# A change to a kernel

A Trainium2 kernel in raw Bass. Each change is traced through the code before it is run; then its result is given, and at the end why.

## The inputs

The reference program's inputs, by name, type and shape:

~~~text
L0_attn_x: float32 [1, 2048, 128]
L0_attn_qkv_w: float32 [128, 384]
L0_attn_qkv_b: float32 [384]
L0_attn_out_w: float32 [128, 128]
L0_attn_out_b: float32 [128]
L0_attn_g_attn: float32 [128]
L0_attn_b_attn: float32 [128]
L0_attn_g1: float32 [128]
L0_attn_b1: float32 [128]
L0_attn_g2: float32 [128]
L0_attn_b2: float32 [128]
L0_attn_w_ctx: float32 [128, 128]
L0_attn_w_x: float32 [128, 128]
L0_attn_b_inl: float32 [128]
L0_attn_ff_w1: float32 [128, 512]
L0_attn_ff_b1: float32 [512]
L0_attn_ff_w2: float32 [512, 128]
L0_attn_ff_b2: float32 [128]
L0_ffn_ln1_w: float32 [128]
L0_ffn_ln1_b: float32 [128]
L0_ffn_ln2_w: float32 [128]
L0_ffn_ln2_b: float32 [128]
L0_ffn_attn_gate_w: float32 [128, 8]
L0_ffn_q_w: float32 [8, 128, 128]
L0_ffn_q_b: float32 [8, 128]
L0_ffn_k_w: float32 [128, 128]
L0_ffn_k_b: float32 [128]
L0_ffn_v_w: float32 [128, 128]
L0_ffn_v_b: float32 [128]
L0_ffn_o_w: float32 [8, 128, 128]
L0_ffn_o_b: float32 [8, 128]
L0_ffn_rel_table: float32 [129, 128]
L0_ffn_ff_gate_w: float32 [128, 16]
L0_ffn_ff_w1: float32 [16, 128, 64]
L0_ffn_ff_b1: float32 [16, 64]
L0_ffn_ff_w2: float32 [16, 64, 128]
L0_ffn_ff_b2: float32 [16, 128]
L0_c: float32 [1, 128]
L0_wmod: float32 [128, 768]
L1_attn_W_attn: float32 [128, 384]
L1_attn_b_attn: float32 [384]
L1_attn_W_proj: float32 [128, 128]
L1_attn_b_proj: float32 [128]
L1_ffn_gate_kernel: float32 [128, 8]
L1_ffn_w0: float32 [8, 128, 512]
L1_ffn_w1: float32 [8, 128, 512]
L1_ffn_wo: float32 [8, 512, 128]
L1_c: float32 [1, 128]
L1_wmod: float32 [128, 768]
~~~

## The kernel

This version passes the check below. Parts that the changes do not touch are left out, as marked.

~~~python
from contextlib import ExitStack
import numpy as np
import concourse.bass as bass
from concourse import mybir
F32 = mybir.dt.float32
BF16 = mybir.dt.bfloat16
F32R = mybir.dt.float32r
U32 = mybir.dt.uint32
ALU = mybir.AluOpType
ACT = mybir.ActivationFunctionType
AX = mybir.AxisListType
class Semaphores:
    def __init__(self, nc):
        self.nc, self.taken = nc, []
    def of(self, tag):
        def make(name):
            self.taken.append(self.nc.alloc_semaphore(name=tag + name))
# ... lines 18 to 23 left out
P = 128; S = 2048; H = 16; HD = 8
QB = 512
# ... lines 26 to 34 stand in the diff
HALF = 64
NEG = -3.0e38
# ... lines 37 to 42 stand in the diff
CHUNKS = [(n, c) for n in range(N_PAIR) for c in chunk_order(n)]
CHUNK_NO = {x: k for k, x in enumerate(CHUNKS)}
# ... lines 45 to 48 left out
UNITS = [(n, c, t) for n, c in CHUNKS for t in range(4*c+4)]
LAST_UNIT = {x[:2]: e for e, x in enumerate(UNITS)}
PAIR_ENDS = {LAST_UNIT[CHUNKS[4*n+3]]: n for n in range(N_PAIR)}
PIECES_A_PAIR = len(PIECES)//N_PAIR
def unit_cols(e):
    _, c, t = UNITS[e]
    f = max(0, P*(t-4*c))
# ... lines 56 to 62 stand in the diff
    piece = turn = 0
    while True:
# ... lines 65 to 70 left out
        if turn in split: offers.append((max(pe, room+HOP, split[turn]+HOP, rows.get(turn-2, 0)), 0, "turn"))
# ... lines 72 to 82 left out
        start, _, kind = min((o for o in offers if o[0] <= soonest+NEAR_ENOUGH), key=lambda o: o[1])
# ... lines 84 to 92 left out
        elif kind == "turn":
# ... lines 94 to 97 left out
            moves.append((vector, "rows", turn))
            tensor_order.append(("turn", turn)); turn += 1
# ... lines 100 to 106 stand in the diff
            summed.append(pe)
            tensor_order.append(("pv", p))
# ... lines 109 to 127 left out
RING_ORDER = [x for x in TENSOR_ORDER if x[0] in ("piece", "turn")]
RING_NO = {x: j for j, x in enumerate(RING_ORDER)}
# ... lines 130 to 146 stand in the diff
            sp.dma_start(self.kb[at, 0, :], self.k_const(h)).then_inc(self.s_const, 16)
# ... lines 148 to 172 stand in the diff
        sb = lambda n, s, d=F32: ctx.enter_context(nc.sbuf_tensor(tag+n, s, d))
        sem = c.semaphores.of(tag)
        ps = lambda n, s, d=F32: ctx.enter_context(nc.psum_tensor(tag+n, s, d))
        qb, kb = head_rows.qb, head_rows.kb
# ... lines 177 to 180 left out
        zeros = sb("zeros", [P, QB], BF16)
# ... lines 182 to 184 left out
        strips = sb("strips", [P, 2, S]); sums = sb("sums", [P, NB, 2, SEGMENT])
        total = sb("total", [P, 2, SEGMENT]); inverse = sb("inverse", [P, 2, SEGMENT])
        normed = sb("normed", [P, 2, QB]); bias = sb("bias", [P, 1])
        p1 = ps("p1", [P, P1_BANKS, QB])
        s2 = ps("s2", [P, 2, 2, QB])
# ... lines 190 to 193 left out
        s_scores = sem("scores_ready"); s_exp = sem("probs_ready"); s_pv = sem("pv_done"); s_copy = sem("out_copied")
        s_out = [sem(f"out_stored{i}") for i in range(2)]
        s_back = [sem(f"out_back{b}") for b in range(NB)]
        s_total = sem("sums_added"); s_inv = sem("inverse_ready"); s_both = sem("strips_added")
        s_wide = sem("inverse_wide"); s_norm = sem("divided"); s_proj = sem("projected"); s_ctx = sem("ctx_written"); s_dst = sem("dst_written")
        s_bias_ps = sem("bias_product"); s_bias = sem("bias_ready")
        block = ctx.enter_context(nc.Block())
        def head(h): return slice(HALF*h, HALF*h+HALF)
# ... lines 202 to 210 stand in the diff
                sp.wait_ge(s_free, RING_NO["turn", k]+1)
                for h in range(2):
                    sp.dma_start(qb[HALF*h+MROW:HALF*h+MROW+2, n%3, b*QB:(b+1)*QB], turned[8*h:8*h+8, k%2, :]).then_inc(s_rows[k%2], 16)
            def store(k):
                n, b = CHUNKS[k]
                sp.wait_ge(s_copy, k+1)
                sp.dma_start(o_dram[n, :, b*QB:(b+1)*QB], o_sb[:, k%2, :]).then_inc(s_out[k%2], 16)
            def bring_back(b):
# ... lines 219 to 232 stand in the diff
        @block.gpsimd
        def _(pool):
            pool.memset(nothing[:], 0.0).then_inc(s_zero, 1)
            pool.wait_ge(s_zero, 1)
            pool.memset(zeros[:], 0.0).then_inc(s_zero, 1)
            for k in range(len(CHUNKS)):
                pool.wait_ge(s_nm, k+1)
                if k >= 2: pool.wait_ge(s_item, RING_NO["turn", k-2]+1)
# ... lines 241 to 279 left out
            def finish(j):
                cols = slice(FINAL[j]*QB, (FINAL[j]+1)*QB)
                dve.wait_ge(s_proj, j+1)
                dve.tensor_scalar(ctx_out[:, cols], p1[:, 2, :], bias[:, 0:1], None, ALU.add).then_inc(s_ctx, 1)
                dve.wait_ge(s_ctx, j+1)
                dve.scalar_tensor_tensor(out=dst[:, cols], in0=ctx_out[:, cols], scalar=gain, in1=base[:, cols],
                                         op0=ALU.mult, op1=ALU.add).then_inc(s_dst, 1)
# ... lines 287 to 303 left out
        def _(pe):
# ... lines 305 to 317 left out
            def turn(k, at):
                pe.wait_ge(s_split, 2*k+2)
                room(at)
                pe.transpose(p1[:, at%P1_BANKS, :].bitcast(BF16)[0:16, 0:P], split[:, k%2, :, :, :].rearrange("p h a t -> p (h a t)"), c.ident_bf[:, :]).then_inc(s_item, 1)
# ... lines 322 to 334 left out
            def pv(p):
# ... lines 336 to 342 left out
                for e in (2*p, 2*p+1):
                    t = UNITS[e][2]
                    f, w = unit_cols(e)
                    for h in range(2):
                        strip = 64*h+32*(t%2)
                        mm = pe.matmul(acc[strip:strip+HD+1, f:QB], vb[:, 2*n+h, t, :], probs[:, e%N_PROBS, h, 0:w],
                                       start=(t == 0 or (t == 1 and b > 0)), stop=(t >= 4*b+2), skip_group_check=True)
                mm.then_inc(s_pv, 1)
            def widen(j):
                if j == 0: pe.wait_ge(s_free, N_RING)
                pe.wait_ge(s_inv, j+1)
                if j >= 2: pe.wait_ge(s_norm, j-1)
# ... lines 355 to 360 stand in the diff
                pe.matmul(p1[:, 2, :], weights[:, :], normed[:, j%2, :], start=True, stop=True).then_inc(s_proj, 1)
            pe.matmul(p1[:, 2, 0:1], weights[:, :], v_bias, start=True, stop=True).then_inc(s_bias_ps, 1)
            pe.wait_ge(s_zero, 2)
            pe.matmul(acc[:, :], zeros[:, 0:P], zeros[:, :], start=True, stop=True)
            for kind, x in TENSOR_ORDER:
# ... lines 366 to 369 left out
                if kind == "pv" and 2*x+1 in AFTER:
                    for step, j in AFTER[2*x+1]:
# ... lines 372 to 378 stand in the diff
def layer_norms(nc, tag, c, norms):
    with ExitStack() as ctx:
# ... lines 381 to 464 stand in the diff
        sem = c.semaphores.of(tag)
        full = sb("full", [P, 2, QB], F32)
        rest = sb("rest", [P, 2, QB], F32)
        parts = {k: sb("part_" + k, [P, 2, S], BF16) for k in "hml"}
        qk_ps = ctx.enter_context(nc.psum_tensor(tag + "qk_ps", [P, 2, QB], F32))
        v_ps = ctx.enter_context(nc.psum_tensor(tag + "v_ps", [P, 2, QB], F32))
        s_qk = sem("qk_ready"); s_full = sem("full_ready"); s_high = sem("high_ready"); s_rest = sem("rest_ready")
        s_mid = sem("mid_ready"); s_low = sem("low_ready"); s_v = sem("v_ready"); s_vcopy = sem("v_copied"); s_ones = sem("ones_ready")
        units = [(w, b) for b in range(NB) for w in range(2)]
        block = ctx.enter_context(nc.Block())
# ... lines 475 to 514 left out
        def _(pool):
            pool.memset(vb[:, :, :, HD:HD + 1], 1.0).then_inc(s_ones, 1)
            for i, (w, b) in enumerate(units):
                cols = slice(b * QB, (b + 1) * QB)
                pool.wait_ge(s_mid, i + 1)
                if i: pool.wait_ge(s_low, i)
                pool.tensor_tensor(parts["l"][:, w, cols], rest[:, i % 2, :], parts["m"][:, w, cols],
                                   ALU.subtract).then_inc(s_low, 1)
        @block.sync
        def _(sp):
# ... lines 525 to 539 stand in the diff
        sb = lambda n, s: ctx.enter_context(nc.sbuf_tensor(tag + n, s, F32))
        sem = c.semaphores.of(tag)
        drive = sb("drive", [P, S])
        change = sb("change", [P, 2, QB])
        u_ps = ctx.enter_context(nc.psum_tensor(tag + "u_ps", [P, NB, QB], F32))
        v_ps = ctx.enter_context(nc.psum_tensor(tag + "v_ps", [P, NB, QB], F32))
        s_drive_ps = sem("drive_product"); s_zero = sem("v_zeroed")
        s_pre = sem("before_tanh"); s_u = sem("u_ready"); s_change = sem("change_ready"); s_v = sem("v_ready"); s_xs = sem("xs_ready")
        block = ctx.enter_context(nc.Block())
# ... lines 549 to 560 left out
        def _(act):
            for b in range(NB):
                act.wait_ge(s_drive_ps, b + 1)
                act.activation(drive[:, b * QB:(b + 1) * QB], u_ps[:, b, :], ACT.Identity, bias=bias).then_inc(s_xs, 1)
            with act.Fori(0, STEPS) as n:
                for b in range(NB):
                    act.wait_ge(s_pre, n * NB + b + 1)
                    act.activation(u_ps[:, b, :], u_ps[:, b, :], ACT.Tanh).then_inc(s_u, 1)
# ... lines 569 to 585 left out
def gelu_ffn(nc, tag, c, src, w1, b1, w2, b2, base, gain, x):
    F = 4
    with ExitStack() as ctx:
        sb = lambda n, s: ctx.enter_context(nc.sbuf_tensor(tag + n, s, F32))
        sem = c.semaphores.of(tag)
# ... lines 591 to 593 left out
        o_ps = ctx.enter_context(nc.psum_tensor(tag + "o_ps", [P, 2, QB], F32))
        s_h = sem("h_ready"); s_g = sem("gelu_ready"); s_o = sem("o_ready"); s_total = sem("total_ready"); s_x = sem("x_ready")
        block = ctx.enter_context(nc.Block())
# ... lines 597 to 613 left out
        def _(act):
            for b in range(NB):
                if b >= 2: act.wait_ge(s_o, b - 1)
                for f in range(F):
                    act.wait_ge(s_h, F * b + f + 1)
                    act.activation(hidden[:, b % 2 * F + f, :], h_ps[:, f, :], ACT.Gelu, bias=b1(f)).then_inc(s_g, 1)
# ... lines 620 to 629 left out
def top2_gates(nc, tag, c, src, gate_w, n_experts, rows, rows_bf=None, in_parts=False, token_gates=None):
# ... lines 631 to 633 left out
    with ExitStack() as ctx:
        sb = lambda n, s, d=F32: ctx.enter_context(nc.sbuf_tensor(tag + n, s, d))
        sem = c.semaphores.of(tag)
# ... lines 637 to 649 left out
        s_token = sem("token_rows_ready"); s_turn = sem("turned"); s_rows = sem("rows_ready")
        block = ctx.enter_context(nc.Block())
# ... lines 652 to 663 left out
        def _(act):
            act.wait_ge(s_gap, 1)
            act.activation(ratio[:, :], gap[:, :], ACT.Exp).then_inc(s_ratio, 1)
            for b in range(NB):
                act.wait_ge(s_turn, b + 1)
                if rows_bf is not None: act.activation(rows_bf[:, b * QB:(b + 1) * QB], turn_ps[0:R, b % 2, :], ACT.Copy)
                act.activation(rows[:, b * QB:(b + 1) * QB], turn_ps[0:R, b % 2, :], ACT.Copy).then_inc(s_rows, 1)
        @block.vector
        def _(dve):
# ... lines 673 to 706 left out
            if in_parts:
# ... lines 708 to 711 left out
                for k in range(2):
                    dve.tensor_copy(token[:, :, k * E:(k + 1) * E], part[:, k, :, :])
                dve.tensor_tensor(token[:, :, 2 * E:3 * E], rest[:, :, :], part[:, 1, :, :], ALU.subtract).then_inc(s_token, 1)
# ... lines 715 to 721 stand in the diff
        v_ps = ctx.enter_context(nc.psum_tensor(tag + "v_ps", [P, 2, QB], F32))
        s_k = sem("k_ready"); s_copy = sem("k_copied"); s_v = sem("v_ready"); s_vcopy = sem("v_copied"); s_side = sem("sides_ready")
        block = ctx.enter_context(nc.Block())
        @block.tensor
        def _(pe):
            for b in range(NB):
                if b >= 2: pe.wait_ge(s_copy, b - 1)
                pe.matmul(k_ps[:, b % 2, :], k_w, src[:, b * QB:(b + 1) * QB], start=True, stop=True).then_inc(s_k, 1)
                if b >= 2: pe.wait_ge(s_vcopy, b - 1)
                for k in range(4):
                    t = 4 * b + k
                    mm = pe.matmul(v_ps[:, b % 2, k * D:(k + 1) * D], src[:, t * P:(t + 1) * P], v_w, start=True, stop=True)
                mm.then_inc(s_v, 1)
        @block.scalar
        def _(act):
            for b in range(NB):
                act.wait_ge(s_k, b + 1)
# ... lines 739 to 744 stand in the diff
                dve.wait_ge(s_v, b + 1)
                dve.tensor_tensor(values[:, 4 * b:4 * b + 4, :], v_ps[:, b % 2, :].rearrange("p (t d) -> p t d", t=4),
# ... lines 747 to 752 stand in the diff
        sem = c.semaphores.of(tag)
        all_q = sb("all_q", [P, 2, QB])
        q_ps = ctx.enter_context(nc.psum_tensor(tag + "q_ps", [P, 2, QB], F32))
        mask_ps = ctx.enter_context(nc.psum_tensor(tag + "mask_ps", [P, 4, QB], F32))
        s_q = sem("q_ready"); s_copy = sem("q_copied"); s_mask = sem("masks_ready"); s_pick = sem("picked")
        units = [(b, e) for b in range(NB) for e in range(EA)]
# ... lines 759 to 764 stand in the diff
                pe.matmul(q_ps[:, i % 2, :], q_w[:, e, :], src[:, cols], start=True, stop=True).then_inc(s_q, 1)
                if i >= 2: pe.wait_ge(s_pick, 2 * (i - 1))
                for k in range(2):
                    mm = pe.matmul(mask_ps[:, i % 2 * 2 + k, :], c.pick_bf[0:32, EA * (1 + k) + e, :], rows_bf[:, cols], start=True, stop=True)
                mm.then_inc(s_mask, 1)
        @block.scalar
        def _(act):
            for i, (b, e) in enumerate(units):
                act.wait_ge(s_q, i + 1)
                if i >= 2: act.wait_ge(s_pick, 2 * (i - 1))
                act.activation(all_q[:, i % 2, :], q_ps[:, i % 2, :], ACT.Identity, scale=float(D) ** -0.5, bias=q_bias(e)).then_inc(s_copy, 1)
# ... lines 776 to 787 left out
NEAR = 64
WINDOW = P + 2 * NEAR
def moa_near_bias(nc, tag, c, rel, queries, near, band_dram):
    W = 2 * P
# ... lines 792 to 794 left out
        sb = lambda n, s: ctx.enter_context(nc.sbuf_tensor(tag + n, s, F32))
        sem = c.semaphores.of(tag)
# ... lines 797 to 803 left out
        block = ctx.enter_context(nc.Block())
        @block.tensor
        def _(pe):
            for t in range(TILES):
                if t >= 4: pe.wait_ge(s_copy, t - 3)
                pe.matmul(band_ps[:, t % 4, 0:W], queries[:, t // NT, t % NT * P:(t % NT + 1) * P], rel,
                          start=True, stop=True).then_inc(s_band, 1)
        @block.scalar
        def _(act):
            for t in range(TILES):
                act.wait_ge(s_band, t + 1)
                if t % 4 == 0 and t >= 8:
                    act.wait_ge(s_store[t // 4 - 2], 16)
                    act.wait_ge(s_far, t - 4)
                act.activation(band[:, t // 4 % 2, t % 4, :], band_ps[:, t % 4, 0:W], ACT.Copy).then_inc(s_copy, 1)
        @block.sync
        def _(sp):
            def load(b):
                sp.wait_ge(s_store[b], 16)
                for half in range(2):
                    at = 4 * b * P * W + ((W - 1) * NEAR + P if half else P - NEAR)
                    src = bass.AP(band_dram.tensor, at, [[W - 1, NEAR], [P * W, 4], [1, P + NEAR]])
                    sp.dma_start(near[NEAR * half:NEAR * (half + 1), 4 * b:4 * b + 4, NEAR * half:NEAR * half + P + NEAR],
                                 src).then_inc(s_near[b], 16)
# ... lines 828 to 833 left out
        def _(pool):
            pool.memset(near[0:NEAR, :, P + NEAR:WINDOW], 0.0).then_inc(s_zero, 1)
            pool.wait_ge(s_zero, 1)
            pool.memset(near[NEAR:P, :, 0:NEAR], 0.0).then_inc(s_zero, 1)
            pool.wait_ge(s_zero, 2)
# ... lines 839 to 846 left out
        def _(dve):
            for t in range(TILES):
                dve.wait_ge(s_copy, t + 1)
                dve.tensor_copy(far[:, t, :], band[:, t // 4 % 2, t % 4, 0:W:W - 1]).then_inc(s_far, 1)
                if t >= 8 and t % 4 == 3: side(dve, t // 4 - 2)
            side(dve, BATCHES - 2)
            side(dve, BATCHES - 1)
# ... lines 854 to 857 left out
        sb = lambda n, s, d=F32: ctx.enter_context(nc.sbuf_tensor(tag + n, s, d))
        sem = c.semaphores.of(tag)
        ps = lambda n, s: ctx.enter_context(nc.psum_tensor(tag + n, s, F32))
# ... lines 861 to 863 left out
        sums = sb("sums", [P, 2, C]); total = sb("total", [P, 2]); weight = sb("weight", [P, 2])
        s_ps = ps("s_ps", [P, C, QB]); turn_ps = ps("turn_ps", [P, 2, QB]); acc = ps("acc", [P, 2, QB])
        s_scores = sem("scores_ready"); s_max = sem("piece_maxima"); s_neg = sem("negmax_ready"); s_exp = sem("probs_ready")
# ... lines 867 to 869 left out
        block = ctx.enter_context(nc.Block())
# ... lines 871 to 887 left out
            def turn(i, k):
                pe.wait_ge(s_scaled, C * i + k + 1)
                if k >= 2: pe.wait_ge(s_copy_v, 2 * i + k - 1)
                elif i: pe.wait_ge(s_copy_a, 2 * (i - 1) + k + 1)
                for j in range(4):
                    mm = pe.transpose(turn_ps[:, k % 2, j * P:(j + 1) * P], probs[:, i % 2, k * QB + j * P:k * QB + (j + 1) * P], c.ident[:, :])
                mm.then_inc(s_turn, 1)
# ... lines 895 to 961 left out
        sb = lambda n, s: ctx.enter_context(nc.sbuf_tensor(tag + n, s, F32))
        sem = c.semaphores.of(tag)
        routed = sb("routed", [P, 2, QB])
        mask_ps = ctx.enter_context(nc.psum_tensor(tag + "mask_ps", [P, 4, QB], F32))
# ... lines 966 to 968 left out
        block = ctx.enter_context(nc.Block())
# ... lines 970 to 987 left out
        def finish(dve, b):
            dve.wait_ge(s_used, EA * (b + 1))
            dve.tensor_tensor(dst[:, b * QB:(b + 1) * QB], base[:, b * QB:(b + 1) * QB], o_ps[:, b % 2, :], ALU.add).then_inc(s_dst, 1)
# ... lines 991 to 1004 left out
        sb = lambda n, s: ctx.enter_context(nc.sbuf_tensor(tag + n, s, F32))
        sem = c.semaphores.of(tag)
# ... lines 1007 to 1013 left out
        block = ctx.enter_context(nc.Block())
# ... lines 1015 to 1033 left out
        def _(act):
            for i, (b, e) in enumerate(units):
                act.wait_ge(s_h, i + 1)
                if i >= 2: act.wait_ge(s_gated, i - 1)
                act.activation(hidden[:, i % 2, :], h_ps[:, i % 2, :], ACT.Relu, bias=b1(e)).then_inc(s_relu, 1)
        def finish(dve, b):
            cols = slice(b * QB, (b + 1) * QB)
            dve.wait_ge(s_used, PAIRS * (b + 1))
            dve.tensor_tensor(total[:, b % 2, :], base[:, cols], o_ps[:, b % 2, :], ALU.add).then_inc(s_total, 1)
            dve.wait_ge(s_total, b + 1)
            dve.scalar_tensor_tensor(out=x[:, cols], in0=total[:, b % 2, :], scalar=gain, in1=x[:, cols],
                                     op0=ALU.mult, op1=ALU.add).then_inc(s_x, 1)
        @block.vector
        def _(dve):
            for i, (b, e) in enumerate(units):
                dve.wait_ge(s_relu, i + 1)
                dve.wait_ge(s_g, i + 1)
                if i >= 2: dve.wait_ge(s_used, i - 1)
                dve.tensor_tensor(gated[:, i % 2, :], hidden[:, i % 2, :], g_ps[:, i % 2, :], ALU.mult).then_inc(s_gated, 1)
                if e == 1 and b: finish(dve, b - 1)
            finish(dve, NB - 1)
# ... lines 1055 to 1058 left out
        sb = lambda n, s, d=F32: ctx.enter_context(nc.sbuf_tensor(tag + n, s, d))
        sem = c.semaphores.of(tag)
        ps = lambda n, s: ctx.enter_context(nc.psum_tensor(tag + n, s, F32))
# ... lines 1062 to 1076 left out
        block = ctx.enter_context(nc.Block())
# ... lines 1078 to 1082 left out
            def load(e, u):
                one = lambda a: a[bass.ds(e, 1)]
                sp.dma_start(w_sb[:, u, 0, :], one(w0).rearrange("e d f -> (e d) f")).then_inc(s_load[u], 16)
                sp.dma_start(w_sb[:, u, 1, :], one(w1).rearrange("e d f -> (e d) f")).then_inc(s_load[u], 16)
                sp.dma_start(gates[:, u, :], one(rows_dram).rearrange("e s -> (e s)").partition_broadcast(P)).then_inc(s_load[u], 16)
                sp.dma_start(wo_sb[:, u, :, :], one(wo).rearrange("e (f p) d -> (e p) f d", p=P)).then_inc(s_load[u], 16)
# ... lines 1089 to 1199 left out
    at, n = {}, 0
    for name in VECTORS:
        at[name] = n
# ... lines 1203 to 1216 left out
        self.ident, self.averages, self.ones = cut["ident"], cut["averages"], cut["ones"]
        self.spread_heads = cut["spread_heads"]
        self.counting, self.eps, self.one = cut["counting"], cut["eps"], cut["one"]
        self.pick_pair = cut["pick_pair"].rearrange("p (k m) -> p k m", m=P)
        self.ident_bf, self.ones_bf = cut["ident_bf"], cut["ones_bf"]
        self.ident_halves, self.mask_q, self.mask_k = (cut[n].rearrange("p (a m) -> p a m", a=2) for n in ("ident_halves", "mask_q", "mask_k"))
        self.pick_bf = cut["pick_bf"].rearrange("p (k m) -> p k m", m=P)
def modulation(nc, c, modulations, vectors, at, weights):
    with ExitStack() as ctx:
        sem = c.semaphores.of("mod_")
        silu = ctx.enter_context(nc.sbuf_tensor("mod_silu", [P, 2], F32))
        sign = ctx.enter_context(nc.sbuf_tensor("mod_sign", [P, 2, 2], F32))
        size = ctx.enter_context(nc.sbuf_tensor("mod_size", [P, 2, 2], F32))
        mod_ps = ctx.enter_context(nc.psum_tensor("mod_ps", [P, 2, 6], F32))
        s_silu = sem("silu_ready"); s_mod = sem("product"); s_step = sem("step")
        block = ctx.enter_context(nc.Block())
        @block.scalar
        def _(act):
            act.activation(silu[:, :], vectors[:, at["L0_c"]:at["L1_c"] + 1], ACT.Silu).then_inc(s_silu, 1)
        @block.tensor
        def _(pe):
            pe.wait_ge(s_silu, 1)
            for layer in range(2):
                for i in range(6):
                    mm = pe.matmul(mod_ps[:, layer, i:i + 1], weights[:, layer, i * P:(i + 1) * P], silu[:, layer:layer + 1],
                                   start=True, stop=True)
            mm.then_inc(s_mod, 1)
# ... lines 1244 to 1257 left out
def adaln_kernel(nc, ins, out):
    at, n_vec = vector_columns()
    with ExitStack() as ctx:
        sb = lambda n, s, d=F32: ctx.enter_context(nc.sbuf_tensor(n, s, d))
        dram = lambda n, s, d=F32: nc.dram_tensor(n, s, d, kind="Internal").ap()
        x = sb("x", [P, S])
        vectors = sb("vectors", [P, n_vec])
# ... lines 1265 to 1267 left out
        w_qkv = sb("w_qkv", [P, 2, 3 * D])
        w_out = sb("w_out", [P, 2, D])
        w_ctx = sb("w_ctx", [P, D]); w_x = sb("w_x", [P, D])
        ff_w1 = sb("ff_w1", [P, 4 * P]); ff_w2 = sb("ff_w2", [P, 4, D])
        modulations = sb("modulations", [P, 2, 6]); gate_w1 = sb("gate_w1", [P, 8]); pick_segment = sb("pick_segment", [P, QB // SEGMENT, P])
# ... lines 1273 to 1279 stand in the diff
        def vec(name, k=0): return vectors[:, at[name] + k:at[name] + k + 1]
        def mod(layer, i): return modulations[:, layer, i:i + 1]
        def start_loads(sp, loads, signal):
            for dst, src in loads: sp.dma_start(dst, src).then_inc(signal, 16)
        first = [(vectors[:, :], ins["vectors"]), (w_mod[:, 0, :], ins["L0_wmod"]), (w_mod[:, 1, :], ins["L1_wmod"]),
# ... lines 1285 to 1292 left out
            def _(sp):
                start_loads(sp, first, s_load)
                start_loads(sp, later, s_later)
                sp.wait_ge(s_load, 16 * len(first))
# ... lines 1297 to 1299 left out
                def _(sp):
                    sp.wait_ge(signal, 16 * len(loads))
# ... lines 1302 to 1305 left out
                def _(sp):
                    sp.dma_start(out, t).then_inc(s_store, 16)
                    sp.wait_ge(s_store, 16)
        def causal_attention(layer, src, q_bias, k_bias, v_bias, out_bias, ctx_out, gain, base, dst):
            with ExitStack() as own:
                vb = own.enter_context(nc.sbuf_tensor(f"vb{layer}", [P, H, NT, HD + 1], F32))
                qb = own.enter_context(nc.sbuf_tensor(f"qb{layer}", [P, 3, S], BF16))
                kb = own.enter_context(nc.sbuf_tensor(f"kb{layer}", [P, 3, S], BF16))
                sem = c.semaphores.of(f"rows{layer}_")
                s_stored = [sem(f"block_stored{b}") for b in range(NB)]
                consts_of = lambda name: (lambda n: ins[name].bitcast(BF16)[n]) if layer else (lambda n: ins[name].bitcast(BF16))
                head_rows = HeadRows(qb, kb, q_rows, k_rows, consts_of(f"q_const{layer}"), consts_of(f"k_const{layer}"), not layer, s_stored, sem)
                qkv(nc, f"qkv{layer}_", c, src, w_qkv[:, layer, :], q_bias, k_bias, vb, q_rows, k_rows, head_rows, s_stored)
                attention(nc, f"att{layer}_", c, head_rows, vb, o_dram, w_out[:, layer, :], v_bias, out_bias, ctx_out, gain, base, dst, pick_segment)
        with ExitStack() as own:
            t = lambda n: own.enter_context(nc.sbuf_tensor(n, [P, S], F32))
            h, normed, attended = t("h0"), t("normed0"), t("attended0")
            layer_norms(nc, "ln0_", c, [(x, h, mod(0, 1), mod(0, 0)), (h, normed, vec("g_attn"), vec("b_attn"))])
# ... lines 1324 to 1330 left out
        with ExitStack() as own:
# ... lines 1332 to 1335 left out
            with ExitStack() as inner:
# ... lines 1337 to 1342 left out
                with nc.Block() as block:
# ... lines 1344 to 1346 left out
                    def _(pool):
                        pool.memset(o_b[:, :], 0.0).then_inc(s_z, 1)
                    @block.sync
                    def _(sp):
                        sp.wait_ge(s_z, 1)
                        loads[:] = [(gate_w[:, :], ins["L0_ffn_attn_gate_w"]), (q_w[:, :, :], ins["L0_ffn_q_w"].rearrange("e d h -> d e h")),
# ... lines 1353 to 1357 left out
                                 *((moe_b2[16 * k:16 * k + 16, :], ins["L0_ffn_ff_b2"]) for k in range(3)), (moe_gate[:, :], ins["L0_ffn_ff_gate_w"])]
                        start_loads(sp, loads, s_w)
# ... lines 1360 to 1371 stand in the diff
                    moa_near_bias(nc, "near_", c, rel[:, :], queries, near, band_dram)
                    moa_attention(nc, "moa_", c, keys, values, queries, near, token_gates, queries)
# ... lines 1374 to 1442 left out
    rel = np.asarray(inputs["L0_ffn_rel_table"])
# ... lines 1444 to 1451 left out
    ins = {n: nc.dram_tensor("in_" + n, a.shape, mybir.dt.from_np(a.dtype), kind="ExternalInput").ap() for n, a in arrays.items()}
# ... lines 1453 to 1456 left out
~~~

## The check

Each version is built for the chip and then run in the instruction-level simulator with its race detector on. The run must end, and the outputs must be finite and agree with the reference within bounds. A version can fail by a data race, a semaphore race, a deadlock, NaN or inf, wrong values, a read of memory that it has not written, or a refusal by the build. The simulator fills memory that was never written with NaN and refuses most reads of bytes that still belong to an earlier tile.

## Change 1, to the kernel above

~~~diff
--- before.py
+++ after.py
@@ -26,9 +26,8 @@
 NT = S//P
 NB = S // QB
 N_PAIR = H//2
-PLACES_Q = {"h": (0, 1, 3), "m": (3, 1, 2), "l": (5, 1, 1)}
-PLACES_K = {"h": (1, 2, 3), "m": (2, 2, 2), "l": (0, 1, 1)}
-STORES_A_BLOCK = 12
+STORES_A_BLOCK = 6
+FIRST_RANGES = [(0, 1), (1, 2), (2, 4)]
 NROW = 48
 CROWS = 16
 MROW = 52
@@ -37,6 +36,7 @@
 P1_BANKS = 3
 SEGMENT = 64
 BACK_LOADS = 4
+WARMERS = 10
 N_PROBS = 6
 def chunk_order(n):
     return [0, 1, 2, 3] if n == 0 else [3, 2, 1, 0]
@@ -56,7 +56,7 @@
     return f, QB-f
 def order_of_work():
     HOP, NEAR_ENOUGH, LANDING = 200, 150, 4000
-    moves = [(0.0, "load", n) for n in range(3)]
+    moves = [(5000.0+16000*n+3000*part, "load", (n, part)) for n in (1, 2) for part in range(4)]
     pe = vector = scalar = 0.0
     freed, split, rows, scored, exps, summed, copied, due = [], {}, {}, [], [], [], {}, []
     tensor_order, scalar_order = [], []
@@ -100,7 +100,7 @@
         elif kind == "scores":
             pe = start+0.48*unit_cols(e)[1]+30+120*(unit_cols(e)[0] > 0)
             scored.append(pe)
-            if e in PAIR_ENDS and PAIR_ENDS[e]+3 < N_PAIR: moves.append((pe, "load", PAIR_ENDS[e]+3))
+            if e in PAIR_ENDS and PAIR_ENDS[e]+3 < N_PAIR: moves += [(pe+3000*part, "load", (PAIR_ENDS[e]+3, part)) for part in range(4)]
             tensor_order.append(("scores", e))
         else:
             pe = start+1.667*unit_cols(2*p)[1]+200
@@ -130,17 +130,17 @@
 N_RING = len(RING_ORDER)
 FINAL = chunk_order(N_PAIR-1)
 END = [LAST_UNIT[N_PAIR-1, b] for b in FINAL]
-AFTER = {END[0]+8: [("widen", 0)], END[0]+10: [("project", 0)], END[1]+6: [("widen", 1)], END[2]: [("project", 1)]}
+AFTER = {END[1]: [("widen", 0)], END[1]+4: [("project", 0)], END[2]: [("widen", 1)], END[3]: [("project", 1)]}
 class HeadRows:
     def __init__(self, qb, kb, q_rows, k_rows, q_const, k_const, same_constants, s_stored, sem):
         self.qb, self.kb, self.q_rows, self.k_rows = qb, kb, q_rows, k_rows
         self.q_const, self.k_const, self.same = q_const, k_const, same_constants
         self.s_stored = s_stored
         self.s_const = sem("first_constants_loaded")
-        self.s_first = [sem(f"first_pair_loaded{b}") for b in range(NB)]
+        self.s_first = [sem(f"first_pair_loaded{i}") for i in range(len(FIRST_RANGES))]
         self.s_load = [sem(f"pair_loaded{u}") for u in range(3)]
         self.n_const = 16*(4+4*same_constants)
-        self.n_load = 16*(8-2*same_constants)
+        self.n_load = 16*(16-2*same_constants)
     def load_first_constants(self, sp):
         for h in range(2):
             at = slice(HALF*h+NROW, HALF*h+HALF)
@@ -148,25 +148,32 @@
             sp.dma_start(self.qb[at, 0, :], self.q_const(h)).then_inc(self.s_const, 16)
             if self.same:
                 for u in (1, 2): sp.dma_start(self.kb[at, u, :], self.k_const(h)).then_inc(self.s_const, 16)
-    def load_first(self, sp, b):
-        cols = slice(b*QB, (b+1)*QB)
-        sp.wait_ge(self.s_stored[b], 16*STORES_A_BLOCK)
+    def copies(self, h, n, u, cols):
+        head, width = 2*n+h, cols.stop-cols.start
+        q, k = self.q_rows[head], self.k_rows[head]
+        at = lambda dst, g, many: dst[HALF*h+HD*g:HALF*h+HD*(g+many), u, cols]
+        flat = lambda rows: rows.rearrange("g r s -> (g r) s")[:, cols]
+        again = lambda rows, many: rows[:, cols].unsqueeze(0).to_broadcast([many, HD, width])
+        keys = [(at(self.kb, 0, 3), flat(k)), (at(self.kb, 3, 2), flat(k[0:2])), (at(self.kb, 5, 1), k[0][:, cols])]
+        queries = [(at(self.qb, 0, 3), again(q[0], 3)), (at(self.qb, 3, 2), again(q[1], 2)), (at(self.qb, 5, 1), q[2][:, cols])]
+        return keys, queries
+    def load_first(self, sp, r):
+        first, last = FIRST_RANGES[r]
+        for b in range(first, last): sp.wait_ge(self.s_stored[b], 16*STORES_A_BLOCK)
         for h in range(2):
-            for dst, rows in ((self.kb, self.k_rows), (self.qb, self.q_rows)):
-                sp.dma_start(dst[HALF*h:HALF*h+NROW, 0, cols], rows[h].rearrange("g r s -> (g r) s")[:, cols]).then_inc(self.s_first[b], 16)
-    def load(self, sp, n):
-        u = n%3
-        for h in range(2):
-            at = slice(HALF*h, HALF*h+NROW)
-            const = slice(HALF*h+NROW, HALF*h+HALF)
-            for dst, rows in ((self.kb, self.k_rows), (self.qb, self.q_rows)):
-                sp.dma_start(dst[at, u, :], rows[2*n+h].rearrange("g r s -> (g r) s")).then_inc(self.s_load[u], 16)
-            sp.dma_start(self.qb[const, u, :], self.q_const(2*n+h)).then_inc(self.s_load[u], 16)
-            if not self.same: sp.dma_start(self.kb[const, u, :], self.k_const(2*n+h)).then_inc(self.s_load[u], 16)
+            for rows in self.copies(h, 0, 0, slice(first*QB, last*QB)):
+                for dst, src in rows: sp.dma_start(dst, src).then_inc(self.s_first[r], 16)
+    def load(self, sp, n, part):
+        u, h = n%3, part//2
+        const = slice(HALF*h+NROW, HALF*h+HALF)
+        for dst, src in self.copies(h, n, u, slice(0, S))[part%2]: sp.dma_start(dst, src).then_inc(self.s_load[u], 16)
+        if part%2: sp.dma_start(self.qb[const, u, :], self.q_const(2*n+h)).then_inc(self.s_load[u], 16)
+        elif not self.same: sp.dma_start(self.kb[const, u, :], self.k_const(2*n+h)).then_inc(self.s_load[u], 16)
     def await_chunk(self, pe, n, b):
         if n == 0:
             if b == 0: pe.wait_ge(self.s_const, self.n_const)
-            pe.wait_ge(self.s_first[b], 64)
+            r = min(b, 2)
+            if b < 3: pe.wait_ge(self.s_first[r], 16*12)
         elif b == chunk_order(n)[0]: pe.wait_ge(self.s_load[n%3], self.n_load*(n//3+(n%3 > 0)))
 def attention(nc, tag, c, head_rows, vb, o_dram, weights, v_bias, out_bias, ctx_out, gain, base, dst, pick_segment):
     with ExitStack() as ctx:
@@ -202,9 +209,9 @@
         def copies(k, parity): return (k-parity)//2+1
         @block.sync
         def _(sp):
-            def load(n):
-                if n >= 3: sp.wait_ge(s_scores, LAST_UNIT[CHUNKS[4*(n-3)+3]]+1)
-                head_rows.load(sp, n)
+            def load(n, part):
+                if n >= 3 and part == 0: sp.wait_ge(s_scores, LAST_UNIT[CHUNKS[4*(n-3)+3]]+1)
+                head_rows.load(sp, n, part)
             def max_rows(k):
                 n, b = CHUNKS[k]
                 if k >= 2: sp.wait_ge(s_rows[k%2], 32*(k//2))
@@ -219,14 +226,12 @@
                 k = CHUNK_NO[N_PAIR-1, b]
                 cols = slice(b*QB, (b+1)*QB)
                 for parity in range(2): sp.wait_ge(s_out[parity], 16*copies(k, parity))
-                for half in range(2):
-                    parts = o_dram.rearrange("n (h r) s -> (n h) r s", h=2)[:, 32*half:32*half+HD+1, cols]
-                    sp.dma_start(strips[:, half, cols], parts[:, 0:HD, :]).then_inc(s_back[b], 16)
-                    sp.dma_start(sums[:, b, half, :], parts[:, HD, :].rearrange("h (j s) -> h j s", s=SEGMENT)).then_inc(s_back[b], 16)
-            head_rows.load_first(sp, NB-1)
+                parts = [o_dram.rearrange("n (h r) s -> (n h) r s", h=2)[:, 32*half:32*half+HD+1, cols] for half in range(2)]
+                for half in range(2): sp.dma_start(sums[:, b, half, :], parts[half][:, HD, :].rearrange("h (j s) -> h j s", s=SEGMENT)).then_inc(s_back[b], 16)
+                for half in range(2): sp.dma_start(strips[:, half, cols], parts[half][:, 0:HD, :]).then_inc(s_back[b], 16)
+            for k in (1, 2): head_rows.load_first(sp, k)
             for kind, x in MOVE_ORDER:
-                if kind == "load":
-                    if x: load(x)
+                if kind == "load": load(*x)
                 elif kind == "rows": max_rows(x)
                 elif kind == "store": store(x)
                 else: bring_back(x)
@@ -355,6 +360,8 @@
                 for k in range(QB//SEGMENT):
                     mm = pe.matmul(p1[:, j%2, SEGMENT*k:SEGMENT*(k+1)], pick_segment[:, k, :], inverse[:, j%2, :], start=True, stop=True)
                 mm.then_inc(s_wide, 1)
+            def warm():
+                for _ in range(WARMERS): pe.matmul(s2[:, 0, 0, :], zeros[:, 0:P], zeros[:, :], start=True, stop=True)
             def project(j):
                 pe.wait_ge(s_norm, j+1)
                 if j: pe.wait_ge(s_ctx, j)
@@ -372,7 +379,9 @@
                         if step == "widen": widen(j)
                         else: project(j)
             for j in range(2, NB):
+                warm()
                 widen(j)
+                warm()
                 project(j)
 D = P
 EPS = 1e-5
@@ -381,84 +390,82 @@
         sb = lambda n, s: ctx.enter_context(nc.sbuf_tensor(tag + n, s, F32))
         ps = lambda n, s: ctx.enter_context(nc.psum_tensor(tag + n, s, F32))
         sem = c.semaphores.of(tag)
-        centred = sb("centred", [P, 4, QB])
-        squares = sb("squares", [P, 2, QB])
+        stats = sb("stats", [P, 2, 4, 6])
+        moments = sb("moments", [P, 2, 4, 2])
         deviation = sb("deviation", [P, 2, 4])
         rstd = sb("rstd", [P, 2, 4])
-        diagonal = sb("diagonal", [P, 2, QB])
-        scaled = sb("scaled", [P, 2, QB])
-        mean_ps = ps("mean_ps", [P, 2, QB])
-        var_ps = ps("var_ps", [P, 2, QB])
-        bcast_ps = ps("bcast_ps", [P, 2, QB])
-        s_mean = sem("mean_ready"); s_cent = sem("centred"); s_sq = sem("squared"); s_var = sem("var_ready")
-        s_dev = sem("deviation_ready"); s_rstd = sem("rstd_ready"); s_diag = sem("diagonal_ready")
-        s_bc = sem("rstd_broadcast"); s_mul = sem("scaled"); s_out = sem("normed")
+        shift = sb("shift", [P, 2, 4])
+        tokens = sb("tokens", [P, 2, QB])
+        token_ps = ps("token_ps", [P, 2, QB])
+        back_ps = ps("back_ps", [P, 2, QB])
+        s_token = sem("tokens_turned"); s_stats = sem("stats_ready"); s_moments = sem("moments_ready")
+        s_dev = sem("deviation_ready"); s_rstd = sem("rstd_ready"); s_shift = sem("shift_ready")
+        s_norm = sem("tokens_normed"); s_back = sem("turned_back"); s_out = sem("normed")
         n_all = NB * len(norms)
         at = lambda i: (norms[i // NB], slice(i % NB * QB, (i % NB + 1) * QB))
         block = ctx.enter_context(nc.Block())
         @block.tensor
         def _(pe):
-            for t in range(n_all + 2):
-                if t < n_all:
-                    i = t
-                    (src, _, _, _), cols = at(i)
-                    if i >= NB: pe.wait_ge(s_out, i - NB + 1)
-                    if i >= 2: pe.wait_ge(s_cent, i - 1)
-                    pe.matmul(mean_ps[:, i % 2, :], c.averages[:, :], src[:, cols], start=True, stop=True).then_inc(s_mean, 1)
-                if 1 <= t <= n_all:
-                    i = t - 1
-                    pe.wait_ge(s_sq, i + 1)
-                    if i >= 2: pe.wait_ge(s_dev, i - 1)
-                    for k in range(4):
-                        mm = pe.matmul(var_ps[:, i % 2, k:k + 1], squares[:, i % 2, k * P:(k + 1) * P],
-                                       c.averages[:, 0:1], start=True, stop=True)
-                    mm.then_inc(s_var, 1)
-                if t >= 2:
-                    i = t - 2
-                    pe.wait_ge(s_diag, i + 1)
-                    if i >= 2: pe.wait_ge(s_mul, i - 1)
-                    pe.matmul(bcast_ps[:, i % 2, :], c.ones[:, :], diagonal[:, i % 2, :], start=True, stop=True).then_inc(s_bc, 1)
+            def turn(i):
+                (src, _, _, _), cols = at(i)
+                if i >= NB: pe.wait_ge(s_out, i - NB + 1)
+                if i >= 2: pe.wait_ge(s_norm, i - 1)
+                for k in range(4):
+                    mm = pe.transpose(token_ps[:, i % 2, k * P:(k + 1) * P], src[:, cols.start + k * P:cols.start + (k + 1) * P], c.ident[:, :])
+                mm.then_inc(s_token, 1)
+            def turn_back(i):
+                pe.wait_ge(s_norm, i + 1)
+                if i >= 2: pe.wait_ge(s_out, i - 1)
+                for k in range(4):
+                    mm = pe.transpose(back_ps[:, i % 2, k * P:(k + 1) * P], tokens[:, i % 2, k * P:(k + 1) * P], c.ident[:, :])
+                mm.then_inc(s_back, 1)
+            for t in range(n_all + 1):
+                if t < n_all: turn(t)
+                if t: turn_back(t - 1)
         @block.vector
         def _(dve):
-            for t in range(n_all + 2):
-                if t < n_all:
-                    i = t
-                    (src, _, _, _), cols = at(i)
-                    dve.wait_ge(s_mean, i + 1)
-                    if i >= 4: dve.wait_ge(s_sq, i - 3)
-                    dve.tensor_tensor(centred[:, i % 4, :], src[:, cols], mean_ps[:, i % 2, :], ALU.subtract).then_inc(s_cent, 1)
-                if 1 <= t <= n_all:
-                    i = t - 1
-                    dve.wait_ge(s_dev, i + 1)
-                    dve.reciprocal(rstd[:, i % 2, :], deviation[:, i % 2, :]).then_inc(s_rstd, 1)
-                    dve.wait_ge(s_rstd, i + 1)
-                    if i >= 2: dve.wait_ge(s_bc, i - 1)
-                    for k in range(4):
-                        ins = dve.tensor_scalar(diagonal[:, i % 2, k * P:(k + 1) * P], c.ident[:, :],
-                                                rstd[:, i % 2, k:k + 1], None, ALU.mult)
-                    ins.then_inc(s_diag, 1)
-                if t >= 2:
-                    i = t - 2
-                    dve.wait_ge(s_bc, i + 1)
-                    if i >= 2: dve.wait_ge(s_out, i - 1)
-                    dve.tensor_tensor(scaled[:, i % 2, :], centred[:, i % 4, :], bcast_ps[:, i % 2, :], ALU.mult).then_inc(s_mul, 1)
+            def statistics(i):
+                dve.wait_ge(s_token, i + 1)
+                for k in range(4):
+                    ins = dve.bn_stats(stats[:, i % 2, k, :], token_ps[:, i % 2, k * P:(k + 1) * P])
+                ins.then_inc(s_stats, 1)
+                dve.wait_ge(s_stats, i + 1)
+                if i >= 2: dve.wait_ge(s_dev, i - 1)
+                for k in range(4):
+                    ins = dve.bn_aggr(moments[:, i % 2, k, :], stats[:, i % 2, k, :])
+                ins.then_inc(s_moments, 1)
+            def inverse(i):
+                dve.wait_ge(s_dev, i + 1)
+                if i >= 2: dve.wait_ge(s_norm, i - 1)
+                dve.reciprocal(rstd[:, i % 2, :], deviation[:, i % 2, :]).then_inc(s_rstd, 1)
+                dve.wait_ge(s_rstd, i + 1)
+                dve.scalar_tensor_tensor(out=shift[:, i % 2, :], in0=moments[:, i % 2, :, 0], scalar=-1.0, in1=rstd[:, i % 2, :],
+                                         op0=ALU.mult, op1=ALU.mult).then_inc(s_shift, 1)
+            for i in range(n_all):
+                statistics(i)
+                inverse(i)
         @block.scalar
         def _(act):
-            for t in range(n_all + 2):
+            def deviations(i):
+                act.wait_ge(s_moments, i + 1)
+                if i >= 2: act.wait_ge(s_rstd, i - 1)
+                act.activation(deviation[:, i % 2, :], moments[:, i % 2, :, 1], ACT.Sqrt, bias=c.eps).then_inc(s_dev, 1)
+            def normalise(i):
+                act.wait_ge(s_shift, i + 1)
+                if i >= 2: act.wait_ge(s_back, i - 1)
+                for k in range(4):
+                    ins = act.activation(tokens[:, i % 2, k * P:(k + 1) * P], token_ps[:, i % 2, k * P:(k + 1) * P], ACT.Identity,
+                                         scale=rstd[:, i % 2, k:k + 1], bias=shift[:, i % 2, k:k + 1])
+                ins.then_inc(s_norm, 1)
+            def finish(i):
+                (_, dst, scale, bias), cols = at(i)
+                act.wait_ge(s_back, i + 1)
+                act.activation(dst[:, cols], back_ps[:, i % 2, :], ACT.Identity, scale=scale, bias=bias).then_inc(s_out, 1)
+            for t in range(n_all + 1):
                 if t < n_all:
-                    i = t
-                    act.wait_ge(s_cent, i + 1)
-                    if i >= 2: act.wait_ge(s_var, i - 1)
-                    act.activation(squares[:, i % 2, :], centred[:, i % 4, :], ACT.Square).then_inc(s_sq, 1)
-                if 1 <= t <= n_all:
-                    i = t - 1
-                    act.wait_ge(s_var, i + 1)
-                    act.activation(deviation[:, i % 2, :], var_ps[:, i % 2, 0:4], ACT.Sqrt, bias=c.eps).then_inc(s_dev, 1)
-                if t >= 2:
-                    i = t - 2
-                    (_, dst, scale, bias), cols = at(i)
-                    act.wait_ge(s_mul, i + 1)
-                    act.activation(dst[:, cols], scaled[:, i % 2, :], ACT.Identity, scale=scale, bias=bias).then_inc(s_out, 1)
+                    deviations(t)
+                    normalise(t)
+                if t: finish(t - 1)
 def qkv(nc, tag, c, src, weights, q_bias, k_bias, vb, q_rows, k_rows, head_rows, s_stored):
     with ExitStack() as ctx:
         sb = lambda n, s, d: ctx.enter_context(nc.sbuf_tensor(tag + n, s, d))
@@ -525,15 +532,12 @@
             head_rows.load_first_constants(sp)
             for b in range(NB):
                 cols = slice(b * QB, (b + 1) * QB)
-                for w, (rows, places) in enumerate(((q_rows, PLACES_Q), (k_rows, PLACES_K))):
+                for w, rows in enumerate((q_rows, k_rows)):
                     i = 2 * b + w
-                    for kind, s in (("h", s_high), ("m", s_mid), ("l", s_low)):
+                    for g, (kind, s) in enumerate((("h", s_high), ("m", s_mid), ("l", s_low))):
                         sp.wait_ge(s, i + 1)
-                        first, step, count = places[kind]
-                        part = parts[kind][:, w, cols]
-                        for g in range(first, first + step * count, step):
-                            sp.dma_start(rows[:, g, :, cols], part).then_inc(s_stored[b], 16)
-                if b: head_rows.load_first(sp, b - 1)
+                        sp.dma_start(rows[:, g, :, cols], parts[kind][:, w, cols]).then_inc(s_stored[b], 16)
+                if b == 1: head_rows.load_first(sp, 0)
 def liquid(nc, tag, c, ctx_in, w_ctx, w_x, bias, xs, x2, dst):
     STEPS = 8
     with ExitStack() as ctx:
@@ -715,7 +719,7 @@
             else:
                 dve.tensor_tensor(token[:, :, 0:E], weighed[:, 0, :, :], weighed[:, 1, :, :], ALU.add).then_inc(s_token, 1)
 EA = 8
-def moa_keys(nc, tag, c, src, k_w, k_bias, v_w, v_bias, rel, keys, values):
+def moa_keys(nc, tag, c, src, k_w, k_bias, v_w, v_bias, rel, keys, values, q_bias, scaled_q_bias):
     with ExitStack() as ctx:
         sem = c.semaphores.of(tag)
         k_ps = ctx.enter_context(nc.psum_tensor(tag + "k_ps", [P, 2, QB], F32))
@@ -739,6 +743,7 @@
                 act.activation(keys[:, 1, b * QB:(b + 1) * QB], k_ps[:, b % 2, :], ACT.Identity, bias=k_bias).then_inc(s_copy, 1)
         @block.vector
         def _(dve):
+            dve.tensor_scalar(scaled_q_bias[:, :], q_bias, float(D) ** -0.5, None, ALU.mult)
             for b in range(NB):
                 cols = slice(b * QB, (b + 1) * QB)
                 dve.wait_ge(s_copy, b + 1)
@@ -747,6 +752,7 @@
                                   v_bias[:, :].unsqueeze(1).to_broadcast([P, 4, D]), ALU.add).then_inc(s_vcopy, 1)
                 dve.tensor_scalar(keys[:, 0, cols], keys[:, 1, cols], rel[:, 0:1], None, ALU.add)
                 dve.tensor_scalar(keys[:, 2, cols], keys[:, 1, cols], rel[:, 2 * P - 1:2 * P], None, ALU.add).then_inc(s_side, 1)
+WARMERS = 16
 def moa_queries(nc, tag, c, src, q_w, q_bias, rows_bf, queries):
     with ExitStack() as ctx:
         sb = lambda n, s: ctx.enter_context(nc.sbuf_tensor(tag + n, s, F32))
@@ -759,6 +765,8 @@
         block = ctx.enter_context(nc.Block())
         @block.tensor
         def _(pe):
+            for n in range(WARMERS):
+                pe.matmul(mask_ps[:, 3, :], c.ident_bf[:, :], c.pick_bf[:, 0:4, :].rearrange("p k m -> p (k m)"), start=True, stop=True)
             for i, (b, e) in enumerate(units):
                 cols = slice(b * QB, (b + 1) * QB)
                 if i >= 2: pe.wait_ge(s_copy, i - 1)
@@ -1273,7 +1281,7 @@
         s_load = ctx.enter_context(nc.semaphore("inputs_loaded"))
         s_later = ctx.enter_context(nc.semaphore("later_inputs_loaded"))
         s_store = ctx.enter_context(nc.semaphore("output_stored"))
-        q_rows = dram("q_rows", [H, NROW // HD, HD, S], BF16); k_rows = dram("k_rows", [H, NROW // HD, HD, S], BF16)
+        q_rows = dram("q_rows", [H, 3, HD, S], BF16); k_rows = dram("k_rows", [H, 3, HD, S], BF16)
         o_dram = dram("o_parts", [N_PAIR, P, S])
         band_dram = dram("band", [2 * NT, P, 2 * P]); gates_dram = dram("gate_rows", [8, S])
         c = Constants(consts, consts_bf, Semaphores(nc))
@@ -1360,12 +1368,8 @@
                 layer_norms(nc, "ln3_", c, [(x, h, mod(0, 4), mod(0, 3)), (h, normed, vec("ln1_w"), vec("ln1_b"))])
                 await_loads(s_w, loads)
                 top2_gates(nc, "g1_", c, normed, gate_w[:, :], EA, rows, rows_bf, token_gates=token_gates)
-                moa_keys(nc, "keys_", c, normed, kv_w[:, 0, :], vec("k_b"), kv_w[:, 1, :], v_bias, rel, keys, values)
                 scaled_q_bias = u("scaled_q_bias", [P, EA])
-                with nc.Block() as block:
-                    @block.vector
-                    def _(dve):
-                        dve.tensor_scalar(scaled_q_bias[:, :], vectors[:, at["q_b"]:at["q_b"] + EA], float(D) ** -0.5, None, ALU.mult)
+                moa_keys(nc, "keys_", c, normed, kv_w[:, 0, :], vec("k_b"), kv_w[:, 1, :], v_bias, rel, keys, values, vectors[:, at["q_b"]:at["q_b"] + EA], scaled_q_bias)
                 moa_queries(nc, "queries_", c, normed, q_w, lambda e: scaled_q_bias[:, e:e + 1], rows_bf, queries)
                 with ExitStack() as deep:
                     near = deep.enter_context(nc.sbuf_tensor("near", [P, 2 * NT, WINDOW], F32))
~~~

### Trace

1. Hunks in order.
- Constants: `PLACES_Q/K` go, `STORES_A_BLOCK` 12→6, `FIRST_RANGES` and `WARMERS = 10` arrive.
- `order_of_work`: load moves become `(n, part)`, four a pair, 3000 apart.
- `AFTER`: widen/project units move. `HeadRows`: three `s_first`, `n_load` 8→16 DMAs, `copies`, split `load`, new `await_chunk`.
- Attention SP: `load(n, part)`, `bring_back` reordered, ranges 1 and 2 loaded first. PE: `warm` into `s2[:, 0, 0, :]`.
- `layer_norms`: rewritten with transposes and `bn_stats`.
- `qkv`: one store per part. `q_rows`/`k_rows` become `[H, 3, HD, S]`.
- `moa_keys` computes `scaled_q_bias`; `moa_queries` warms `mask_ps[:, 3, :]`.

2. Do the row groups still pair correctly? Old Q groups were h,h,h,m,m,l and old K groups l,h,m,h,m,h, giving hl, hh, hm, mh, mm, lh. New Q is `again(q[0], 3)`, `again(q[1], 2)`, `q[2]`: h,h,h,m,m,l. New K is flat(k)=h,m,l, then h,m, then h: hh, hm, hl, mh, mm, lh. The same six products, summed in another order. Stored index g is 0,1,2 for h,m,l, which matches.

3. Store counts. Each block has 2 w × 3 kinds = 6 DMAs; `16*STORES_A_BLOCK` = 96, the full count. `load_first(0)` runs at b=1 and waits `s_stored[0]`; in attention ranges 1 and 2 wait blocks 1, 2 and 3. The SP has thus waited for all four blocks before any `load(n, part)` reads whole rows.

4. First-load counts. Per range 2 heads × 6 copies = 12, and `await_chunk` waits `16*12` = 192. For n=0, b=0 waits range 0 and the constants, b=1 range 1, b=2 range 2 (columns 1024 to 2047). b=3 waits nothing, but `chunk_order(0)` is 0,1,2,3, so the b=2 wait on the same PE queue covers it.

5. Pair-load counts. Per head: 3 keys, 3 queries, one q constant, and a k constant when not same: 8 or 7. A pair has 16 or 14, equal to `16*(16-2*same)/16`. Slot 1: n=1 waits 1×, n=4 waits 2×, n=7 3×; slot 0: n=3 1×, n=6 2×. Part 0 of n waits for the last scores of pair n-3, and those scores came after PE's full count on that semaphore, so two pairs' increments never mix.

6. Only part 0 waits. Parts 1 to 3 follow on the same SP queue, and their times are later by 3000 each, so the guard is ahead of them. The q constants cover rows 48 to 63 including `MROW`; the maxima rows must land after them. A turn for pair n depends on score pieces of that pair, and the full `s_load` count includes the constants. The piece body itself is left out; the await function's purpose supports this much only.

7. Could a `max_rows` of pair n precede part 3 of pair n on SP, which would hang? Pair 1's parts stand at 21000 to 30000. A pair has 40 units; the exps alone take about 24 full units near 1 µs and 16 narrower ones, so pair 0 lasts over 30 µs, and the maxima of pair 0 must pass the Vector engine first. Rows for chunk 4 therefore fall well after 30000 by estimate. Pair 2 ends at 46000 with two pairs before it. From n=3 there are two whole pairs of slack. The deciding offers are left out, so this is an estimate, not a proof.

8. DMA shapes. `at(self.qb, 0, 3)` is `[24, w]`, source `[3, 8, w]` with step 0 outermost. Equal element counts; the passing `strips[:, half, cols]` from `[16, 8, 512]` likewise mixes ranks. The Trainium skill's DMA page allows a repeated source and merely limits the engines to few. Partitions are contiguous in dim 0.

9. `bring_back`: sums are issued before strips, still four increments, 64 on `s_back[b]`. The consumer is left out; no total has changed.

10. `AFTER`: pair 7 units are 280 to 319, END = 295, 307, 315, 319. New keys 307, 311, 315, 319 are all odd, so `2*x+1` meets each; the sequence widen 0, project 0, widen 1, project 1 is kept. Could an engine hold back an `acc` copy behind `s_proj`? If the Vector queue put finish(0) before the copy of chunk 29, PE would stall before 311. The vector body, `finish` apart, is left out. `scalar_order` in the model suggests the copies sit among the exps on the Scalar engine, where no such tie exists. This stays a residual doubt.

11. `warm` writes `s2` bank (0,0) after the last pv. Its readers are exps; the last pv consumes the last probabilities, so the exps of units 318 and 319 are ordered before it (the wait line is left out). `zeros` was covered by `s_zero` ≥ 2. The global name is later rebound, so 16 run rather than 10; harmless. The PE finishes matmuls in order, so each warm precedes the signalled widen or project.

12. `layer_norms`, n_all = 8. Trip 0: turn(0) gives s_token 1; DVE stats gives s_stats 1, aggregates s_moments 1; ACT s_dev 1; DVE s_rstd 1, s_shift 1; ACT s_norm 1. PE then turn(1), turn_back(0), and ACT finishes 0 after normalise(1).
Trip 4: turn(4) waits s_out ≥ 1 (block 0 of h, finished in ACT trip 1) and s_norm ≥ 3 (normalise(2)). Trip 7: s_out ≥ 4, s_norm ≥ 6. Trip 8: turn_back(7) needs s_norm 8, s_out 6. No cycle: ACT trip t needs turn(t), which needs ACT results of t-2 or before, and for finish(t-1) it needs turn_back(t-1), which needs normalise(t-1) of the trip before.

13. Slots there. `token_ps` is freed by s_norm, which follows the DVE read. `moments` is rewritten after s_dev i-1 and, for shift(i-2), after s_token, which followed s_norm i-1. `rstd` and `shift` wait s_norm i-1; `deviation` waits s_rstd; `tokens` waits s_back; `back_ps` waits s_out. `stats` is protected through s_dev of the previous trip. Each same-engine read after write has a wait: s_stats before bn_aggr, s_rstd before shift, s_dev implying s_moments.
PSUM banks: each half is 512×4 = 2 KiB, one bank, and no two engines use one at once.

14. Values there. Transpose puts tokens on partitions and 128 channels along the free dim; bn_stats writes 6 values, bn_aggr mean and variance, so `deviation` is sqrt(var+eps). shift = -mean·rstd, output x·rstd+shift, turned back, then the per-channel scale and bias. All operands start at partition 0, and the PSUM writes are fp32 transposes. Legal.

15. `scaled_q_bias` is written by DVE in the `moa_keys` block and read by ACT in the next block, the same block boundary the removed block relied on; its input `vectors` was loaded at the start. The `moa_queries` warmers use 4×128 = 512 bf16 columns into bank 3, rewritten by i=1 before s_mask reaches 2. `pick_bf` has at least 24 blocks by its index `EA*(1+k)+e`.

16. Weighing. No counted wait, slot or product is found wrong. The riskiest new access is the qb/kb reload by unguarded parts 1 to 3, closed by `if n >= 3 and part == 0: sp.wait_ge(s_scores, ...)` ahead of them on the queue. A deadlock through left-out orders (steps 7 and 10) is the main remaining possibility. The forecast is a pass.

Verdict before the run: it passes the check (chance of passing: 79 in 100).

### Result

The version failed with a data race.

~~~text
RaceCondition: Single-core race (core 0)
WRITE(att0_nothing) without proper synchronization with prior op READ(qkv0_part_l) that updates rows0_block_stored1 to 96, but this WRITE only waited on rows0_block_stored1 >= 0. The prior op is SDMA packets on HWDGE queue of SP (qSPDynamicHW) engines 0,1,2,3,4,5,6,7,8,9,10,11,12,13,14,15 (#35 on engine 0).
Prior Instruction I-654 :  SP DMACopy wait:S[qkv0_low_ready]>=4 out=[dt.bfloat16@k_rows_set+33280:[[49152, 16], [2048, 8], [1, 512]]] in=[dt.bfloat16@qkv0_part_l_set+2560:[[4096, 128], [1, 1], [1, 512]]] queue=qSPDynamicHW mode=Copy oob_is_err=True cce_op=AluOpType.bypass single_packet=False ant_dge_precooked=False  update:S[rows0_block_stored1]+=16
Current Instruction I-1057 :  PL Memset out=[dt.float32@att0_nothing_set:[[8, 128], [1, 8]]] mode=Const constant=0  update:S[att0_buffers_zeroed]++1
~~~

## Trying a fix

The prior op is the sixth store of block 1. `qkv0_low_ready`>=4 is i = 3, output offset 33280 is 2*8*2048+512 (g = 2), and input offset 2560 is 2048+512 (w = 1). It takes `rows0_block_stored1` to 96. The current op, `pool.memset(nothing[:], 0.0)`, writes bytes that `qkv0_part_l` had, after `qkv` freed them, and knows that count only as >= 0. Before the change, `if b: head_rows.load_first(sp, b - 1)` waited for blocks 0 to 2 inside `qkv`. The line `if b == 1: head_rows.load_first(sp, 0)` waits for block 0 alone; ranges 1 and 2 wait only on attention's SP queue, beside Pool. The stores must land before `qkv` ends. A wait there covers every later writer, where one before the memset would cover Pool only. Block 3's stores have the same lifetime, so they are awaited too.

~~~diff
--- before.py
+++ after.py
@@ -539,4 +539,5 @@
                         sp.dma_start(rows[:, g, :, cols], parts[kind][:, w, cols]).then_inc(s_stored[b], 16)
                 if b == 1: head_rows.load_first(sp, 0)
+            for b in range(1, NB): sp.wait_ge(s_stored[b], 16 * STORES_A_BLOCK)
 def liquid(nc, tag, c, ctx_in, w_ctx, w_x, bias, xs, x2, dst):
     STEPS = 8
~~~

SP now leaves `qkv` only after `s_stored[1]` to `s_stored[3]` reach 96, and `load_first(0)` has waited for block 0. All 24 reads of `parts` thus end before attention reuses their bytes. Each count equals its six stores, already issued, so the waits cannot hang, and no memory is added. The merged first loads stay in attention. Residual risks are a later fault the race hid: the order of SP moves, the moved `AFTER` units or the warming matmuls. Chance of passing: 82 in 100.

The patched version passed the check.

The run confirms that the added waits close the race; on a chip it was not run. The patch cures the fault. It gives up the overlap of the stores of blocks 1 to 3 with the start of attention; block 3's wait inside `qkv` is more than the passing kernel had, and not tested alone. "Pool only" is too narrow, since `pe.wait_ge(s_zero, 2)` passes on the order. "must land before `qkv` ends" is too strong: keeping `parts` allocated through `attention` is another possible mend.

## Why change 1 failed

The deciding rule is in the Trainium skill's DMA page: only the full completion increment shows that all of a transfer's data has landed, and so that its source has been read. For the read alone, the completion of a later packet on each ring that the transfer used would also do. Leaving the `Block` supplied neither. Before the change, SP's waits inside `qkv` protected the `parts` bytes of blocks 0, 1 and 2. A chip could store zeros as low key parts; how often that would happen was not measured.

The trace in hindsight. Step 3 is where it fell short, though the sentence it closed on is true: "The SP has thus waited for all four blocks before any `load(n, part)` reads whole rows." It checked only the DRAM reader. A store also reads its SBUF source, and step 3 assumed that moving the waits for blocks 1 and 2 into attention cost nothing; block 3's wait stood there already, in `load_first(sp, NB-1)`. The diff shows the removed `load_first(sp, b - 1)`, and the printed `parts = {k: sb(...)}` sits in `qkv`'s own `ExitStack`.

Step 7 miscounts: `max(0, P*(t-4*c))` is 0 up to t = 4c, so a pair has 1+5+9+13 = 28 full units and 12 narrower ones, not 24 and 16. Its conclusion only grows safer.

Step 16's "No counted wait, slot or product is found wrong" inherited step 3's gap. Its deadlock doubt is answered by the patched version, which keeps the orders of `MOVE_ORDER` and `AFTER` and passed.

To carry over. When a wait on a DMA store's semaphore moves to a later block, check who may reuse the store's SBUF source after its scope closes, as well as who reads the destination.
